# A change to a kernel

A Trainium2 kernel in raw Bass. Each change is traced through the code before it is run; then its result is given, and at the end why.

## The inputs

From the reference program:

~~~python
kernel_name = 'mk_gnn_ffn_d2_gnn_r8_5d7cdc'
~~~

The reference program's inputs, by name, type and shape:

~~~text
x: float32 [1250, 1024]
src: int32 [21250]
dst: int32 [21250]
L0_gnn_W_self0: float32 [1024, 1024]
L0_gnn_W_neigh0: float32 [1024, 1024]
L0_gnn_b0: float32 [1024]
L0_gnn_W_self1: float32 [1024, 1024]
L0_gnn_W_neigh1: float32 [1024, 1024]
L0_gnn_b1: float32 [1024]
L0_ffn_G1_R: float32 [1, 32, 4, 32]
L0_ffn_G2_R: float32 [4, 16, 1, 16]
L0_ffn_G1_I: float32 [1, 32, 4, 32]
L0_ffn_G2_I: float32 [4, 16, 1, 16]
L0_ffn_bias_real: float32 [512]
L0_ffn_bias_imag: float32 [512]
L1_gnn_W: float32 [1024, 1024]
L1_gnn_a: float32 [1, 2048]
L1_ffn_norm_weight: float32 [1024]
L1_ffn_router_weight: float32 [8, 1024]
L1_ffn_gate_up_weight: float32 [8, 704, 1024]
L1_ffn_down_weight: float32 [8, 1024, 352]
L1_ffn_residual_alpha: float32 []
~~~

## The kernel

This version passes the check below. Parts that the changes do not touch are left out, as marked.

~~~python
import numpy as np
import concourse.bass as bass
from concourse import mybir
from contextlib import ExitStack
F32 = mybir.dt.float32
F32R = mybir.dt.float32r
ALU = mybir.AluOpType
ACT = mybir.ActivationFunctionType
AX = mybir.AxisListType
N, P, D = 1250, 125, 1024
# ... lines 11 to 17 stand in the diff
GH_AT = WL_AT + W_BYTES
GL_AT = GH_AT + G_BYTES
LOCAL_AT = GL_AT + G_BYTES
SBUF_END = 229344
HANDED_AT = SBUF_END - BASE - 5024
class Map:
    def __init__(self, nc, at, name):
        self.nc, self.at, self.name = nc, at, name
    def __call__(self, name, shape, dt=F32):
        size = 2 if dt == mybir.dt.float16 else 4
        for s in shape[1:]:
            size *= s
        t = self.nc.alloc_sbuf_tensor_at(f"{self.name}_{name}", shape, dt, offset=BASE + self.at)
        self.at += -(-size // 32) * 32
        return t
def node_rows(x, t):
    return x[bass.ds(t * P, P), :]
def load_counts(eng, counts, counts_by_src, done, t):
    eng.dma_start(counts[:, :, :].bitcast(F32),
                  counts_by_src[bass.ds(t, 1), :, :, :].rearrange("o s k d -> (o s) k d")).then_inc(done, 16)
class Dense:
    SLOTS = 4
    def __init__(self, nc, ctx, weights, wh, wl, gh, gl, counts, scores):
        self.nc, self.weights = nc, weights
        self.wh, self.wl, self.gh, self.gl, self.counts, self.scores = wh, wl, gh, gl, counts, scores
        bank = lambda s: ctx.enter_context(nc.psum_tensor(f"dense_{s}", [128, 512], F32))
        self.own = [[bank(f"own{u}{j}") for j in range(2)] for u in range(2)]
        self.agg = [[bank(f"agg{u}{j}") for j in range(2)] for u in range(2)]
        self.turned = [self.agg[0][r][:, 0:4 * P].rearrange("p (k n) -> p k n", n=P) for r in range(2)]
        local = Map(nc, RAW_AT, "dense")
        self.raw = local("raw", [128, self.SLOTS, D])
# ... lines 49 to 51 left out
        self.mean = [local(f"mean{j}", [P, H]) for j in range(2)]
        self.y = local("y", [P, D])
        assert local.at <= WH_AT, local.at
        local = Map(nc, LOCAL_AT, "dense")
# ... lines 56 to 60 left out
        self.power, self.eps, self.waits = (local(s, [P, 1]) for s in ("power", "eps", "waits"))
        self.stats = [local(f"stats{u}", [P, 12]) for u in range(2)]
        self.moments = [local(f"moments{u}", [P, 2]) for u in range(2)]
        self.rstd = [local(f"rstd{u}", [P, 1]) for u in range(2)]
        self.score_parts = local("score_parts", [P, 2, 2, 2])
        assert local.at <= HANDED_AT, local.at
        local = Map(nc, GL_AT, "dense_ffn")
        local.at = GL_AT + G_BYTES - 6 * 4 * D
# ... lines 69 to 73 left out
        self.made = nc.alloc_semaphore("dense_made")
        self.ident_ready = nc.alloc_semaphore("dense_ident_ready")
    def load_slice(self, eng, n):
        slot = n % self.SLOTS
        rows = self.weights[n // K][n % K * 128:(n % K + 1) * 128, :]
        eng.dma_start(self.raw[:, slot, :], rows).then_inc(self.raw_loaded[slot], 16)
class WeightSlices:
    def __init__(self, nc, d, name, index, before):
        sem = lambda s: nc.alloc_semaphore(f"{name}_{s}")
        self.d, self.index, self.before = d, index, before
        self.high, self.low, self.used = sem("w_high"), sem("w_low"), sem("w_used")
    def convert(self, act, k):
# ... lines 86 to 91 left out
        act.activation(d.wh[:, k, :], d.raw[:, n % d.SLOTS, :], ACT.Copy).then_inc(self.high, 1)
        if k:
            self.refill(act, k - 1)
    def refill(self, act, k):
        n = self.index * K + k + self.d.SLOTS
        if n < len(self.d.weights) * K:
            act.wait_ge(self.low, k + 1)
            self.d.load_slice(act, n)
    def split(self, dve, k):
        d, n = self.d, self.index * K + k
        dve.wait_ge(self.high, k + 1)
        dve.tensor_tensor(d.wl[:, k, :], d.raw[:, n % d.SLOTS, :], d.wh[:, k, :].bitcast(F32), ALU.subtract).then_inc(self.low, 1)
class Aggregate:
    def __init__(self, nc, d, name, index, before, xt_in, counts_by_src, counts_loaded, deg_inv, bias, residual, out):
        sem = lambda s: nc.alloc_semaphore(f"{name}_{s}")
        self.d, self.before, self.after = d, before, None
# ... lines 108 to 110 left out
        self.deg_inv, self.bias, self.residual, self.out = deg_inv, bias, residual, out
        self.w = WeightSlices(nc, d, name, index, before.w if before is not None else None)
        self.once = sem("once")
        self.xt_loaded = sem("xt_loaded")
        self.x_loaded = sem("x_loaded")
# ... lines 116 to 121 left out
        self.y_ready = sem("y_ready")
# ... lines 123 to 160 left out
    def gpsimd(self, pool):
# ... lines 162 to 174 left out
        def tile(t):
            for j in range(2):
                cols = slice(j * H, (j + 1) * H)
# ... lines 178 to 191 left out
    def scalar(self, act):
# ... lines 193 to 206 left out
        def scale(t, u):
            act.wait_ge(self.y_ready, 2 * t)
            act.wait_ge(self.agg_ready, 2 * t + 2)
            for j in range(2):
                act.activation(d.mean[j][:, :], d.agg[u][j][0:P, :], ACT.Copy,
                               scale=d.dinv[:, bass.ds(t, 1)]).then_inc(self.mean_scaled, 1)
# ... lines 213 to 216 left out
    def scalar_scale_last(self, act):
# ... lines 218 to 220 left out
        for j in range(2):
            act.activation(d.mean[j][:, :], d.agg[1][j][0:P, :], ACT.Copy,
                           scale=d.dinv[:, T - 1:T]).then_inc(self.mean_scaled, 1)
# ... lines 224 to 310 left out
class Project:
    def __init__(self, nc, d, name, index, before, rows, result, normalize=False, relu=False, xt_out=None,
                 bias=None, out=None, score_w=None, counts_ahead=None, unfold=None):
        sem = lambda s: nc.alloc_semaphore(f"{name}_{s}")
        self.d, self.before, self.after = d, before, None
        before.after = self
        self.rows, self.result, self.normalize, self.relu = rows, result, normalize, relu
        self.xt_out, self.bias, self.out, self.score_w = xt_out, bias, out, score_w
        self.counts_ahead, self.unfold = counts_ahead, unfold
        self.w = WeightSlices(nc, d, name, index, before.w)
        self.x_loaded = [sem(f"x_loaded{u}") for u in range(2)]
# ... lines 322 to 327 left out
            self.moments_ready = sem("moments_ready")
            self.rstd_ready = sem("rstd_ready")
            self.var_eps = sem("var_eps")
            self.xn_ready = sem("xn_ready")
        self.turned_ready = sem("turned_ready")
        self.acc_ready = sem("acc_ready")
# ... lines 334 to 336 left out
            self.acc_free = sem("acc_free")
# ... lines 338 to 344 left out
            self.y_ready = sem("y_ready")
# ... lines 346 to 426 left out
    def unfold_all(self, pool):
        C, B, E = 4, 32, 16
        KT, HB = H // 128, B // 2
        train1, train2, w_out = self.unfold
        local = Map(self.d.nc, self.d.unfold_at, "unfold")
# ... lines 432 to 436 left out
        zero, taken = local("zero", [128, 1]), local("taken", [128, 1])
# ... lines 438 to 449 left out
            def then(ins):
                done[0] += 1
                ins.then_inc(self.unfold_step, 1)
                pool.wait_ge(self.unfold_step, steps * k + done[0])
# ... lines 454 to 548 left out
    def turn_low(self, dve, t, u):
        d = self.d
        for r in range(2):
            dve.wait_ge(self.xt_high, 2 * t + r + 1)
            low, high = d.xt[u][:, 1, 4 * r:4 * r + 4, :], d.xt[u][:, 0, 4 * r:4 * r + 4, :].bitcast(F32)
# ... lines 554 to 558 left out
    def result_of(self, dve, t, u, pair):
        d = self.d
        for j in range(2):
            cols = slice(j * H, (j + 1) * H)
# ... lines 563 to 568 left out
            else:
# ... lines 570 to 577 left out
                low = d.gl[0:P, bass.ds(t, 1), cols].rearrange("p o n -> p (o n)")
# ... lines 579 to 610 left out
    def turn(self, pe, t, u, pair):
        d = self.d
        if self.normalize:
            pe.wait_ge(self.xn_ready, t + 1)
        else:
            pe.wait_ge(self.x_loaded[u], 16 * (pair + 1))
        if isinstance(t, int) and t == 0:
            self.before.turned_free(pe)
        else:
            pe.wait_ge(self.xt_low, t)
        for k in range(K):
            ins = pe.transpose(d.turned[k // 4][:, k % 4, :], self.xn_of(u)[:, k * 128:(k + 1) * 128], d.ident[:, :])
            if k == K - 1:
                ins.then_inc(self.turned_ready, 1)
    def tensor(self, pe):
        d = self.d
        def slice_of(u, j, k):
            cols = slice(j * H, (j + 1) * H)
# ... lines 629 to 631 left out
        def first_products():
            self.before.banks_free(pe, 0)
            pe.wait_ge(self.xt_low, 1)
            for k in range(K):
                if k == K - 2:
                    self.turn(pe, 1, 1, 0)
                pe.wait_ge(self.w.low, k + 1)
                for j in range(2):
                    ins = slice_of(0, j, k)
                    if k == K - 1:
                        ins.then_inc(self.acc_ready, 1)
        def products(t, u, j, first):
            if not first:
                pe.wait_ge(self.y_ready if self.result == "residual" else self.acc_free, 2 * t + j - 3)
# ... lines 646 to 649 left out
            ins.then_inc(self.acc_ready, 1)
        def products_last():
            pe.wait_ge(self.y_ready if self.result == "residual" else self.acc_free, 2 * T - 4)
            pe.wait_ge(self.xt_low, T)
            for k in range(K):
                if k == K // 2 and isinstance(self.after, Project):
                    self.after.turn(pe, 0, 0, 0)
                for j in range(2):
                    ins = slice_of(1, j, k)
                    if k == K - 1:
                        ins.then_inc(self.acc_ready, 1)
# ... lines 661 to 715 left out
EDGE_TILE = 128
TILES = 4
CHUNK = TILES * EDGE_TILE
EDGES = 21250
CHUNKS = -(-EDGES // CHUNK)
NONE = 2047
class GraphBuffers:
    def __init__(self, nc):
        place = Map(nc, RAW_AT, "graph")
        self.place = place
        self.node = place("node", [128, N], F16)
# ... lines 727 to 733 stand in the diff
    with ExitStack() as ctx:
        local = Map(nc, GH_AT, name)
        chunks_i = local("chunks_i", [CHUNKS, CHUNK], I32)
        src_i = local("src_i", [128, TILES * CHUNKS], I32)
        dst_i = local("dst_i", [128, TILES * CHUNKS], I32)
# ... lines 739 to 749 left out
        local = Map(nc, LOCAL_AT, name)
# ... lines 751 to 755 left out
        made = sem("made")
# ... lines 757 to 772 left out
        def _(act):
# ... lines 774 to 776 left out
            for i in range(2):
                ks = slice(i * K // 2, (i + 1) * K // 2)
                act.dma_start(graph.raw[:, ks, :], halves[:, ks, :]).then_inc(graph.raw_in[i], 16)
# ... lines 780 to 786 left out
        def _(dve):
            n = [0]
            def then(ins, wait=True):
                n[0] += 1
                ins.then_inc(step, 1)
                if wait:
                    dve.wait_ge(step, n[0])
# ... lines 794 to 803 left out
            low = rows[:, 0:1, :].broadcast_to([1, T, CHUNKS])
# ... lines 805 to 824 left out
def count_project_phase(nc, name, graph, rows, xt_out, wh, wl, gh, gl, counts_by_src, counts_by_dst, deg_inv,
                        counts_ahead):
    sem = lambda s: nc.alloc_semaphore(f"{name}_{s}")
    BANKS = [(0, 418), (418, 416), (834, 416)]
    ROUNDS = [(0, 4), (4, 4), (8, 2)]
    with ExitStack() as ctx:
        ps = lambda s, shape: ctx.enter_context(nc.psum_tensor(f"{name}_{s}", shape, F32))
        local = graph.place
# ... lines 833 to 841 left out
        local = Map(nc, LOCAL_AT, name)
# ... lines 843 to 846 left out
        power, eps, waits = (local(s, [P, 1]) for s in ("power", "eps", "waits"))
        stats = [local(f"stats{u}", [P, 12]) for u in range(2)]
        moments = [local(f"moments{u}", [P, 2]) for u in range(2)]
        rstd = [local(f"rstd{u}", [P, 1]) for u in range(2)]
        assert local.at <= HANDED_AT, local.at
        counted = ps("counted", [128, 3, 512])
        acc = [ps(f"acc{j}", [128, 512]) for j in range(2)]
        turned = [ps(f"turned{r}", [128, 4, P]) for r in range(2)]
        count_turned = ps("count_turned", [128, 512])
        made = sem("made")
        consts = sem("consts")
        x_loaded = [sem(f"x_loaded{u}") for u in range(2)]
        stats_ready = sem("stats_ready")
        moments_ready = sem("moments_ready")
        var_eps = sem("var_eps")
        rstd_ready = sem("rstd_ready")
        xn_ready = sem("xn_ready")
        turned_ready = sem("turned_ready")
# ... lines 865 to 867 left out
        acc_ready = sem("acc_ready")
        acc_high = sem("acc_high")
        acc_free = sem("acc_free")
# ... lines 871 to 883 left out
        fixed = lambda t: isinstance(t, int)
# ... lines 885 to 952 left out
        def _(act):
            def turn(t, u, q):
                act.wait_ge(turned_ready, t + 1)
                if not (fixed(t) and t < 2):
                    act.wait_ge(acc_ready, 2 * t - 2)
                    act.wait_ge(xt_stored[u], 16 * q)
                for r in range(2):
                    act.activation(xt[u][:, 0, 4 * r:4 * r + 4, :], turned[r][:, :, :], ACT.Copy).then_inc(xt_high, 1)
# ... lines 961 to 994 left out
        def _(dve):
# ... lines 996 to 998 left out
            done = dve.alloc_register(f"{name}_hot_made")
# ... lines 1000 to 1010 left out
            def apply(t, u):
                dve.wait_ge(rstd_ready, t + 1)
                dve.tensor_scalar(x[u][:, :], x[u][:, :], moments[u][:, 0:1], rstd[u][:, 0:1],
                                  ALU.subtract, ALU.mult).then_inc(xn_ready, 1)
            def turn(t, u):
                for r in range(2):
                    dve.wait_ge(xt_high, 2 * t + r + 1)
                    ins = dve.tensor_tensor(xt[u][:, 1, 4 * r:4 * r + 4, :], turned[r][:, :, :],
                                            xt[u][:, 0, 4 * r:4 * r + 4, :].bitcast(F32), ALU.subtract)
                ins.then_inc(xt_low, 1)
            def low(t, j):
                dve.wait_ge(acc_high, 2 * t + j + 1)
                part = lambda g: g[0:P, bass.ds(t, 1), j * H:(j + 1) * H].rearrange("p o n -> p (o n)")
                dve.tensor_tensor(part(gl), acc[j][0:P, :], part(gh).bitcast(F32), ALU.subtract).then_inc(acc_free, 1)
            def hots(t):
                first = dve.value_load(graph.bounds[0:1, 0, bass.ds(t, 1)], min_val=0, max_val=CHUNKS - 1)
                last = dve.value_load(graph.bounds[0:1, 1, bass.ds(t, 1)], min_val=1, max_val=CHUNKS)
                with dve.Fori(first, last) as c:
                    for h in range(TILES):
                        dve.wait_ge(hot_free, dve.snap(done) + h)
                        dve.tensor_scalar(hot_dst[h][:, :], graph.node[:, bass.ds(t * P, P)],
                                          graph.dst[:, bass.ds(c * TILES + h, 1)], None, ALU.is_equal)
                        dve.tensor_scalar(hot_src[h][:, :], graph.node[:, :],
                                          graph.src[:, bass.ds(c * TILES + h, 1)], None, ALU.is_equal).then_inc(hot_ready, 1)
# ... lines 1035 to 1059 left out
        def _(pe):
            pe.wait_ge(consts, 2)
            pe.sem_inc(hot_free, TILES - 1)
            done = pe.alloc_register(f"{name}_hot_used")
            pe.reg_mov(done, 0)
            def turn(t, u):
                pe.wait_ge(xn_ready, t + 1)
                pe.wait_ge(xt_low, t)
                for k in range(K):
                    ins = pe.transpose(turned[k // 4][:, k % 4, :], x[u][:, k * 128:(k + 1) * 128], ident[:, :])
                ins.then_inc(turned_ready, 1)
            def count(t):
# ... lines 1072 to 1077 left out
                with pe.Fori(first, last) as c:
                    for h in range(TILES):
                        pe.wait_ge(hot_ready, pe.snap(done) + (h + 1))
# ... lines 1081 to 1088 left out
            def round_of(t, u, r):
                if r == 0:
                    pe.wait_ge(by_dst_ready, t + 1)
                if not (fixed(t) and t == 0 and r == 0):
# ... lines 1093 to 1098 left out
            def products(t, u, j):
                if not (fixed(t) and t == 0):
                    pe.wait_ge(acc_free, 2 * t + j - 1)
                pe.wait_ge(xt_low, t + 1)
                cols = slice(j * H, (j + 1) * H)
                for k in range(K):
                    if fixed(t) and t == 0 and j == 0:
                        pe.wait_ge(w_low, k + 1)
                    pe.matmul(acc[j][0:P, :], xt[u][:, 0, k, :], wh[:, k, cols], start=k == 0, stop=False)
                    pe.matmul(acc[j][0:P, :], xt[u][:, 0, k, :], wl[:, k, cols], start=False, stop=False)
                    ins = pe.matmul(acc[j][0:P, :], xt[u][:, 1, k, :], wh[:, k, cols], start=False, stop=k == K - 1)
                ins.then_inc(acc_ready, 1)
            def step(t, u, q):
                count(t)
                if not fixed(t) or t + 1 < T:
                    turn(t + 1, 1 - u)
# ... lines 1115 to 1117 left out
                products(t, u, 1)
                round_of(t, u, 2)
            turn(0, 0)
            tiles(pe, step)
def attention_phase(nc, name, rows, counts_by_dst, scores, norm_w, router_t, gh, gl, base, tokens, logits):
# ... lines 1123 to 1128 stand in the diff
        counts = [local(f"counts{u}", [P, T, P]) for u in range(2)]
        z = [local(f"z{u}", [P, T, P]) for u in range(2)]
        e = local("e", [P, T, P])
        weight = local("weight", [P, T, P])
        ph = [local(f"ph{u}", [P, T, P], F32R) for u in range(2)]
        pl = [local(f"pl{u}", [P, T, P], F32R) for u in range(2)]
        al_row = local("al_row", [P, T, P])
        x = [local(f"x{u}", [P, D]) for u in range(2)]
        low = local("low", [P, D])
        nw_row = local("nw_row", [P, D])
# ... lines 1139 to 1166 stand in the diff
        al_ready = sem("al_ready")
        counts_loaded = [sem(f"counts_loaded{u}") for u in range(2)]
        x_loaded = [sem(f"x_loaded{u}") for u in range(2)]
        z_ready = sem("z_ready")
        leaky_ready = sem("leaky_ready")
        e_ready = sem("e_ready")
        weight_ready = sem("weight_ready")
# ... lines 1174 to 1194 stand in the diff
        token_t_ready = sem("token_t_ready")
        logit_ready = sem("logit_ready")
        logit_read = sem("logit_read")
        base_stored = [sem(f"base_stored{u}") for u in range(2)]
        token_stored = [sem(f"token_stored{u}") for u in range(2)]
# ... lines 1200 to 1207 left out
        fixed = lambda t: isinstance(t, int)
        block = ctx.enter_context(nc.Block())
        @block.sync
        def _(sp):
            sp.dma_start(nw_row[:, :], norm_w.broadcast_to([P, D])).then_inc(once, 16)
            sp.dma_start(router[:, :, :], router_t.rearrange("p (k e) -> p k e", e=EXPERTS)).then_inc(once, 16)
            def load_counts(t, u):
                sp.dma_start(counts[u][:, :, :], counts_by_dst[bass.ds(t, 1), :, :, :].rearrange("o d k s -> (o d) k s")).then_inc(counts_loaded[u], 16)
            def load_x(t, u):
                sp.dma_start(x[u][:, :], node_rows(rows, t)).then_inc(x_loaded[u], 16)
            def store_token(t, u):
# ... lines 1219 to 1233 stand in the diff
                load_counts(t, t)
                load_x(t, t)
# ... lines 1236 to 1242 stand in the diff
            sp.wait_ge(logit_read, T)
            sp.dma_start(logits, logit_rows[:, :, :]).then_inc(once, 16)
            sp.wait_ge(once, 48)
# ... lines 1246 to 1256 stand in the diff
                    pool.wait_ge(leaky_ready, t - 1)
# ... lines 1258 to 1274 stand in the diff
        @block.scalar
        def _(act):
            act.wait_ge(row_ready, 1)
            for r, (k0, kn) in enumerate([(0, 4), (4, 4), (8, 2)]):
                act.activation(al_row[:, k0:k0 + kn, :],
                               acc[r // 2][r % 2][0:P, 0:kn * P].rearrange("p (k n) -> p k n", n=P), ACT.Copy).then_inc(al_ready, 1)
            def edge_exp(t):
                act.wait_ge(leaky_ready, t + 1)
                act.activation(e[:, :, :], e[:, :, :], ACT.Exp, scale=-1.0).then_inc(e_ready, 1)
            def edge_high(t, u):
                act.wait_ge(weight_ready, t + 1)
                act.activation(ph[u][:, :, :], weight[:, :, :], ACT.Copy).then_inc(ph_ready, 1)
            def turn(t):
# ... lines 1288 to 1329 stand in the diff
                dve.scalar_tensor_tensor(e[:, :, :], z[u][:, :, :], 0.1, z[u][:, :, :], ALU.mult, ALU.max).then_inc(leaky_ready, 1)
# ... lines 1331 to 1387 stand in the diff
            for t in range(T):
                r = t // 4
                ins = pe.matmul(acc[r // 2][r % 2][0:P, (t % 4) * P:(t % 4 + 1) * P],
# ... lines 1391 to 1411 stand in the diff
                for k in range(K):
                    ins = pe.transpose(turned[k // 4][:, k % 4, :], token[u][:, k * 128:(k + 1) * 128], ident[:, :])
                ins.then_inc(turned_ready, 1)
            def route(t):
# ... lines 1416 to 1433 stand in the diff
EXPERTS, TOP, HID = 8, 2, 352
BLOCK = 128
BLOCKS = (TOP * N + EXPERTS * (BLOCK - 1) + EXPERTS) // BLOCK
SLOT_BLOCKS = BLOCKS + 3
HK = 3
# ... lines 1439 to 1442 left out
AT_TOTAL = AT_COUNT + EXPERTS
PLAN = AT_TOTAL + 1
class ExpertBuffers:
    def __init__(self, nc):
        place = Map(nc, 0, "expert")
        self.up_w = place("up_w", [128, 2, 2, K, 2 * HID], F32R)
        self.down_w = place("down_w", [128, 2, 2, HK, D], F32R)
        self.up_raw = place("up_raw", [128, K, 2 * HID])
        self.down_raw = place("down_raw", [128, HK, D])
        self.place = place
        place = Map(nc, 199040, "expert")
        self.plan = place("plan", [1, PLAN], I32)
        self.index = place("index", [128, SLOT_BLOCKS], I32)
        self.row = place("row", [128, SLOT_BLOCKS], I32)
        self.share = place("share", [128, SLOT_BLOCKS])
        self.late_at = place.at
    def load_raw(self, eng, gate_up_t, down_t, e, done):
        eng.dma_start(self.up_raw[:, :, :], gate_up_t[bass.ds(e, 1), :, :].rearrange("o p (k n) -> (o p) k n", n=2 * HID)).then_inc(done, 16)
        eng.dma_start(self.down_raw[:, 0:2, :], down_t[bass.ds(e, 1), 0:256, :].rearrange("o (k p) n -> (o p) k n", p=128)).then_inc(done, 16)
        eng.dma_start(self.down_raw[0:HROWS[2], 2, :], down_t[bass.ds(e, 1), 256:HID, :].rearrange("o p n -> (o p) n")).then_inc(done, 16)
PIECES = [((0, 3), ()), ((3, 6), ()), ((6, 8), (0,)), (None, (1, 2))]
def route_phase(nc, name, buffers, logits, alpha, gate_up_t, down_t):
    sem = lambda s: nc.alloc_semaphore(f"{name}_{s}")
    E = EXPERTS
    with ExitStack() as ctx:
        ps = lambda s, shape: ctx.enter_context(nc.psum_tensor(f"{name}_{s}", shape, F32))
        local = Map(nc, buffers.place.at, name)
        plan_i = buffers.plan
        weight = local("weight", [P, T, TOP])
        scale = local("scale", [P, 1])
# ... lines 1473 to 1476 left out
        total = local("total", [P, T, 1])
# ... lines 1478 to 1482 left out
        both = local("both", [P, T, E])
# ... lines 1484 to 1487 left out
        ones = local("ones", [P, P])
        place = local("place", [P, T, E])
# ... lines 1490 to 1496 left out
        offset = local("offset", [P, E])
# ... lines 1498 to 1503 left out
        sign = local("sign", [1, E])
# ... lines 1505 to 1525 left out
        made = sem("made")
# ... lines 1527 to 1529 left out
        both_ready = sem("both_ready")
# ... lines 1531 to 1591 left out
            def then(ins, wait=True):
                n[0] += 1
                ins.then_inc(step, 1)
                if wait:
                    dve.wait_ge(step, n[0])
# ... lines 1597 to 1682 left out
def expert_phase(nc, name, buffers, tokens, gate_up_t, down_t, out):
    sem = lambda s: nc.alloc_semaphore(f"{name}_{s}")
    E, KU, W2 = EXPERTS, K, 2 * HID
    with ExitStack() as ctx:
        ps = lambda s, shape: ctx.enter_context(nc.psum_tensor(f"{name}_{s}", shape, F32))
        local = buffers.place
# ... lines 1689 to 1697 left out
        waits = local("waits", [128, 2])
# ... lines 1699 to 1706 left out
        turned = [ps(f"turned{r}", [128, 4, BLOCK]) for r in range(2)]
        ht_ps = ps("ht_ps", [128, HK, BLOCK])
        made = sem("made")
# ... lines 1710 to 1728 left out
        y_ready = sem("y_ready")
# ... lines 1730 to 1775 left out
        def _(act):
# ... lines 1777 to 1789 left out
            def result(i):
                act.wait_ge(down_ready, i + 1)
                act.wait_ge(added, 16 * i)
                for j in range(2):
                    ins = act.activation(y[:, j * H:(j + 1) * H], y_ps[j][:, :], ACT.Copy,
                                         scale=buffers.share[:, bass.ds(i, 1)])
# ... lines 1796 to 1831 left out
            total = act.snap(count)
            result(total)
        @block.vector
        def _(dve):
# ... lines 1836 to 1850 left out
            def one_block(i, spare):
# ... lines 1852 to 1854 left out
                dve.tensor_tensor(hidden[:, 0:HID], up_ps[:, :], gate[:, :], ALU.mult).then_inc(hidden_ready, 1)
# ... lines 1856 to 1859 left out
                dve.tensor_tensor(ht[:, 1, :, :], ht_ps[:, :, :], ht[:, 0, :, :].bitcast(F32), ALU.subtract).then_inc(ht_ready, 1)
# ... lines 1861 to 1891 left out
        def _(pe):
            def turn_x(i):
                pe.wait_ge(gathered, 16 * i + 16)
                def turn(side):
                    for k in range(K):
                        ins = pe.transpose(turned[k // 4][:, k % 4, :], x[:, side, k * 128:(k + 1) * 128], ident[:, :])
                    ins.then_inc(x_turned, 1)
# ... lines 1899 to 1904 left out
            def up(i):
# ... lines 1906 to 1910 left out
                for out, c0, done in ((gate_ps, 0, gate_done), (up_ps, HID, up_done)):
                    for k in range(K):
                        high, low = (up_w[:, bass.ds(side, 1), part, k, c0:c0 + HID].rearrange("p o n -> p (o n)") for part in range(2))
# ... lines 1914 to 1916 left out
                    ins.then_inc(done, 1)
            def down(i):
                side = pe.value_load(plan[0:1, bass.ds(AT_SIDE + i, 1)], min_val=0, max_val=1)
                pe.wait_ge(ht_ready, i + 1)
                pe.wait_ge(y_ready, i)
                for j in range(2):
                    for k in range(HK):
                        high, low = (down_w[:, bass.ds(side, 1), part, k, j * H:(j + 1) * H].rearrange("p o n -> p (o n)") for part in range(2))
                        pe.matmul(y_ps[j][:, :], ht[:, 0, k, :], high, start=k == 0, stop=False)
                        pe.matmul(y_ps[j][:, :], ht[:, 0, k, :], low, start=False, stop=False)
# ... lines 1927 to 1937 left out
            total = pe.value_load(plan[0:1, AT_TOTAL:AT_TOTAL + 1], min_val=E, max_val=BLOCKS)
            with pe.Fori(0, total) as i:
# ... lines 1940 to 1943 left out
            down(total)
def gnn_ffn_gnn_moe_kernel(nc, x, edges_src_cols, edges_dst_cols, edges_dst_chunks, w_self0, w_neigh0, bias0,
# ... lines 1946 to 1954 left out
    h0 = dram("h0", [N, D])
    x1 = dram("x1", [N, D])
    x2 = dram("x2", [N, D])
    tokens = dram("tokens", [N, D])
    logits = dram("logits", [P, T, EXPERTS])
# ... lines 1960 to 1967 stand in the diff
    def clear_semaphores(before):
        nc.clear_and_free_semaphores(nc.allocated_since(before))
        nc.all_engine_barrier()
    before = nc.snapshot_sems()
    graph = GraphBuffers(nc)
    prepare_phase(nc, "prepare", graph, edges_dst_chunks, edges_src_cols, edges_dst_cols, w_neigh0)
    count_project_phase(nc, "neigh0", graph, x, xt0, wh, wl, gh, gl, counts_by_src, counts_by_dst, deg_inv,
                        (counts, counts_by_src, counts_loaded[0]))
    dense_phase(nc, wh, wl, gh, gl, counts, scores, counts_loaded, xt0, xt1, counts_by_src, deg_inv, x, h0, x1, x2,
                w_self0, w_neigh1, w_self1, w_ffn, att_w, bias0, bias1, train1, train2, ffn_bias, att_a)
    clear_semaphores(before)
    before = nc.snapshot_sems()
    attention_phase(nc, "att", x2, counts_by_dst, scores, norm_w, router_t, gh, gl, out, tokens, logits)
    experts = ExpertBuffers(nc)
    route_phase(nc, "route", experts, logits, alpha, gate_up_t, down_t)
# ... lines 1983 to 1987 left out
def _layout(inputs):
# ... lines 1989 to 1992 left out
    cols = lambda e: e.reshape(TILES * CHUNKS, EDGE_TILE).T
# ... lines 1994 to 1996 left out
    return dict(
        x=a["x"], edges_src_cols=cols(src), edges_dst_cols=cols(dst), edges_dst_chunks=dst.reshape(CHUNKS, CHUNK),
# ... lines 1999 to 2023 left out
~~~

## The check

Each version is built for the chip and then run in the instruction-level simulator with its race detector on. The run must end, and the outputs must be finite and agree with the reference within bounds. A version can fail by a data race, a semaphore race, a deadlock, NaN or inf, wrong values, a read of memory that it has not written, or a refusal by the build. The simulator fills memory that was never written with NaN and refuses most reads of bytes that still belong to an earlier tile.

## Change 1, to the kernel above

~~~diff
--- before.py
+++ after.py
@@ -11,7 +11,8 @@
 T, K, H = N // P, D // 128, D // 2
 BASE = 16512
 W_BYTES = K * D * 4
-G_BYTES = T * D * 4
+DG = D + 2
+G_BYTES = T * DG * 4
 RAW_AT = 0
 WH_AT = RAW_AT + W_BYTES
 WL_AT = WH_AT + W_BYTES
@@ -727,7 +728,7 @@
         self.src = place("src", [128, TILES * CHUNKS])
         self.dst = place("dst", [128, TILES * CHUNKS])
         self.bounds = place("bounds", [1, 2, T], I32)
-        self.raw = Map(nc, GL_AT + 2 * D * 4, "graph")("raw", [128, K, D])
+        self.raw = Map(nc, GL_AT + 2 * DG * 4, "graph")("raw", [128, K, D])
         self.raw_in = [nc.alloc_semaphore(f"graph_raw_in{i}") for i in range(2)]
 def prepare_phase(nc, name, graph, edges_dst_chunks, edges_src_cols, edges_dst_cols, first_w):
     sem = lambda s: nc.alloc_semaphore(f"{name}_{s}")
@@ -1123,6 +1124,9 @@
     sem = lambda s: nc.alloc_semaphore(f"{name}_{s}")
     EXPERTS = 8
     LARGEST = 3.4028234e38
+    THIRD = DG // 3
+    BANKS = [2, 0, 1]
+    width = lambda b: THIRD if b < 2 else D - 2 * THIRD
     with ExitStack() as ctx:
         ps = lambda s, shape: ctx.enter_context(nc.psum_tensor(f"{name}_{s}", shape, F32))
         local = Map(nc, RAW_AT, name)
@@ -1139,28 +1143,28 @@
         h = [local(f"h{u}", [P, D]) for u in range(2)]
         assert local.at <= GH_AT, local.at
         local = Map(nc, LOCAL_AT, name)
-        y = [local(f"y{u}", [P, D]) for u in range(2)]
         token = [local(f"token{u}", [P, D]) for u in range(2)]
         token_t = local("token_t", [128, K, P])
         ident = local("ident", [P, P])
         square = local("square", [P, P], mybir.dt.int32)
         router = local("router", [128, K, EXPERTS])
         sc = scores
-        ones = local("ones", [P, 2])
-        part_sum = [local(f"part_sum{u}", [P, P]) for u in range(2)]
         small = lambda s: [local(f"{s}{u}", [P, 1]) for u in range(2)]
-        total, rtotal, rstd, rrms, meansq = small("total"), small("rtotal"), small("rstd"), small("rrms"), small("meansq")
+        total = [local(f"total{u}", [P, 2]) for u in range(2)]
+        rtotal = [local(f"rtotal{u}", [P, 2]) for u in range(2)]
+        rstd, var_part, meansq, rrms = small("rstd"), small("var_part"), small("meansq"), small("rrms")
+        both, base_scale, mean_part, base_bias = small("both"), small("base_scale"), small("mean_part"), small("base_bias")
         stats = [local(f"stats{u}", [P, 12]) for u in range(2)]
         moments = [local(f"moments{u}", [P, 2]) for u in range(2)]
-        power, eps, eps_rms, waits = (local(s, [P, 1]) for s in ("power", "eps", "eps_rms", "waits"))
+        power, eps, eps_rms, one, zero, waits = (local(s, [P, 1]) for s in ("power", "eps", "eps_rms", "one", "zero", "waits"))
+        eps_two = local("eps_two", [P, 2])
         logit_rows = local("logit_rows", [P, T, EXPERTS])
         assert local.at <= HANDED_AT, local.at
-        acc = [[ps(f"acc{u}{j}", [128, 512]) for j in range(2)] for u in range(2)]
-        turned = [ps(f"turned{r}", [128, 4, P]) for r in range(2)]
-        sums = ps("sums", [128, 2])
-        logit_ps = ps("logit_ps", [128, EXPERTS])
+        acc = [[ps(f"acc{u}{b}", [128, 512]) for b in range(3)] for u in range(2)]
+        turned_banks = [ps(f"turned{r}", [128, 512]) for r in range(2)]
+        turned = [bank[:, 0:4 * P].rearrange("p (k n) -> p k n", n=P) for bank in turned_banks]
+        logit_ps = turned_banks[1][0:P, 4 * P:4 * P + EXPERTS]
         once = sem("once")
-        part_sum_ready = sem("part_sum_ready")
         made = sem("made")
         consts = sem("consts")
         row_ready = sem("row_ready")
@@ -1174,21 +1178,19 @@
         ph_ready = sem("ph_ready")
         pl_ready = sem("pl_ready")
         acc_ready = sem("acc_ready")
-        sums_ready = sem("sums_ready")
+        acc_free = sem("acc_free")
         total_ready = sem("total_ready")
         rtotal_ready = sem("rtotal_ready")
-        h_ready = sem("h_ready")
-        low_ready = sem("low_ready")
+        below_ready = sem("below_ready")
         exp_ready = sem("exp_ready")
         elu_ready = sem("elu_ready")
         x3_ready = sem("x3_ready")
         stats_ready = sem("stats_ready")
         moments_ready = sem("moments_ready")
         pool_step = sem("pool_step")
-        rstd_ready = sem("rstd_ready")
-        y_ready = sem("y_ready")
-        meansq_ready = sem("meansq_ready")
-        rrms_ready = sem("rrms_ready")
+        both_ready = sem("both_ready")
+        bias_ready = sem("bias_ready")
+        centred_ready = sem("centred_ready")
         token_ready = sem("token_ready")
         base_ready = sem("base_ready")
         turned_ready = sem("turned_ready")
@@ -1219,15 +1221,13 @@
                 sp.wait_ge(token_ready, t + 1)
                 sp.dma_start(node_rows(tokens, t), token[u][:, :]).then_inc(token_stored[u], 16)
             def step(t, u, q):
-                more = not fixed(t) or t + 2 < T
                 if not fixed(t) or t + 3 < T:
                     sp.wait_ge(weight_ready, t + 2)
                     load_counts(t + 3, 1 - u)
-                if not (fixed(t) and t == 0):
-                    store_token(t - 1, 1 - u)
+                store_token(t, u)
                 sp.wait_ge(base_ready, t + 1)
                 sp.dma_start(node_rows(base, t), x[u][:, :]).then_inc(base_stored[u], 16)
-                if more:
+                if not fixed(t) or t + 2 < T:
                     sp.wait_ge(base_stored[u], 16 * q + 16)
                     load_x(t + 2, u)
             for t in range(2):
@@ -1236,7 +1236,6 @@
             sp.wait_ge(weight_ready, 1)
             load_counts(2, 0)
             tiles(sp, step)
-            store_token(T - 1, (T - 1) % 2)
             for u in range(2):
                 sp.wait_ge(token_stored[u], 16 * (T // 2))
                 sp.wait_ge(base_stored[u], 16 * (T // 2))
@@ -1246,11 +1245,13 @@
         @block.gpsimd
         def _(pool):
             pool.iota(square[:, :], pattern=[[1, P]], base=0, channel_multiplier=-1).then_inc(made, 1)
-            pool.memset(power[:, :], -0.5).then_inc(made, 1)
-            pool.memset(eps[:, :], 1e-5).then_inc(made, 1)
-            pool.memset(eps_rms[:, :], 1e-6).then_inc(made, 1)
-            pool.memset(ones[:, :], 1.0).then_inc(made, 1)
-            pool.wait_ge(made, 5)
+            for tile, value in ((power, -0.5), (eps, 1e-5), (eps_rms, 1e-6), (one, 1.0), (zero, 0.0)):
+                pool.memset(tile[:, :], value).then_inc(made, 1)
+            for c, sign in enumerate((1.0, -1.0)):
+                pool.memset(eps_two[:, c:c + 1], sign * 1e-5).then_inc(made, 1)
+                pool.memset(gh[0:P, :, D + c:D + c + 1].bitcast(F32), sign).then_inc(made, 1)
+            pool.memset(gl[0:P, :, D:DG].bitcast(F32), 0.0).then_inc(made, 1)
+            pool.wait_ge(made, 11)
             pool.wait_ge(al_ready, 3)
             def edge_z(t, u):
                 if not (fixed(t) and t < 2):
@@ -1258,17 +1259,28 @@
                 pool.tensor_tensor(z[u][:, :, :], al_row[:, bass.ds(t, 1), :].broadcast_to([P, T, P]),
                                    sc[:, :, 1:2].broadcast_to([P, T, P]), ALU.add).then_inc(z_ready, 1)
             def step(t, u, q):
+                done = [0]
+                def then(ins):
+                    done[0] += 1
+                    ins.then_inc(pool_step, 1)
+                    pool.wait_ge(pool_step, 8 * t + done[0])
+                mean, var = moments[u][:, 0:1], moments[u][:, 1:2]
                 pool.wait_ge(moments_ready, t + 1)
-                pool.tensor_tensor(rstd[u][:, :], moments[u][:, 1:2], eps[:, :], ALU.add).then_inc(pool_step, 1)
-                pool.wait_ge(pool_step, 2 * t + 1)
-                pool.tensor_tensor(rstd[u][:, :], rstd[u][:, :], power[:, :], ALU.pow).then_inc(rstd_ready, 1)
+                if not (fixed(t) and t < 2):
+                    pool.wait_ge(token_ready, t - 1)
+                    pool.wait_ge(base_ready, t - 1)
+                then(pool.tensor_tensor(var_part[u][:, :], var, eps[:, :], ALU.add))
+                then(pool.tensor_tensor(rstd[u][:, :], var_part[u][:, :], power[:, :], ALU.pow))
+                then(pool.tensor_tensor(meansq[u][:, :], var, rstd[u][:, :], ALU.mult))
+                then(pool.tensor_tensor(meansq[u][:, :], meansq[u][:, :], rstd[u][:, :], ALU.mult))
+                then(pool.tensor_tensor(meansq[u][:, :], meansq[u][:, :], eps_rms[:, :], ALU.add))
+                then(pool.tensor_tensor(rrms[u][:, :], meansq[u][:, :], power[:, :], ALU.pow))
+                pool.tensor_tensor(both[u][:, :], rstd[u][:, :], rrms[u][:, :], ALU.mult).then_inc(both_ready, 1)
+                then(pool.tensor_tensor(base_scale[u][:, :], rstd[u][:, :], one[:, :], ALU.add))
+                then(pool.tensor_tensor(mean_part[u][:, :], mean, rstd[u][:, :], ALU.mult))
+                pool.tensor_tensor(base_bias[u][:, :], zero[:, :], mean_part[u][:, :], ALU.subtract).then_inc(bias_ready, 1)
                 if not fixed(t) or t + 3 < T:
                     edge_z(t + 3, 1 - u)
-                pool.wait_ge(meansq_ready, t + 1)
-                pool.tensor_tensor(rrms[u][:, :], meansq[u][:, :], eps_rms[:, :], ALU.add).then_inc(pool_step, 1)
-                pool.wait_ge(pool_step, 2 * t + 2)
-                pool.tensor_tensor(rrms[u][:, :], rrms[u][:, :], power[:, :], ALU.pow).then_inc(rrms_ready, 1)
-                pool.tensor_tensor(x[u][:, :], x[u][:, :], y[u][:, :], ALU.add).then_inc(base_ready, 1)
             for t in range(3):
                 edge_z(t, t % 2)
             tiles(pool, step)
@@ -1288,42 +1300,65 @@
                 act.wait_ge(turned_ready, t + 1)
                 act.wait_ge(logit_ready, t)
                 for r in range(2):
-                    ins = act.activation(token_t[:, 4 * r:4 * r + 4, :], turned[r][:, :, :], ACT.Copy)
+                    ins = act.activation(token_t[:, 4 * r:4 * r + 4, :], turned[r], ACT.Copy)
                 ins.then_inc(token_t_ready, 1)
             def logit(t):
                 act.wait_ge(logit_ready, t + 1)
                 act.activation(logit_rows[:, bass.ds(t, 1), :].rearrange("p o n -> p (o n)"),
-                               logit_ps[0:P, :], ACT.Copy).then_inc(logit_read, 1)
+                               logit_ps, ACT.Copy).then_inc(logit_read, 1)
+            def make_token(t, u):
+                act.wait_ge(both_ready, t + 1)
+                act.wait_ge(centred_ready, t + 1)
+                act.activation(token[u][:, :], token[u][:, :], ACT.Copy, scale=both[u][:, 0:1]).then_inc(token_ready, 1)
+            def make_base(t, u):
+                act.wait_ge(bias_ready, t + 1)
+                act.activation(x[u][:, :], x[u][:, :], ACT.Identity, bias=base_bias[u][:, 0:1],
+                               scale=base_scale[u][:, 0:1]).then_inc(base_ready, 1)
+            def evict(t, u, n):
+                b = BANKS[n]
+                cols = slice(b * THIRD, b * THIRD + width(b))
+                act.wait_ge(acc_ready, 3 * t + n + 1)
+                if n == 0:
+                    act.wait_ge(rtotal_ready, t + 1)
+                    if not (fixed(t) and t == 0):
+                        act.wait_ge(elu_ready, t)
+                        act.wait_ge(x3_ready, t)
+                act.activation(h[u][:, cols], acc[u][b][0:P, 0:width(b)], ACT.Relu, scale=rtotal[u][:, 0:1])
+                act.activation(low[:, cols], acc[u][b][0:P, 0:width(b)], ACT.Relu, scale=rtotal[u][:, 1:2]).then_inc(acc_free, 1)
             def step(t, u, q):
                 ahead = not fixed(t) or t + 2 < T
                 if ahead:
                     edge_exp(t + 2)
-                act.wait_ge(acc_ready, 2 * t + 2)
-                act.wait_ge(rtotal_ready, t + 1)
-                for j in range(2):
-                    act.activation(h[u][:, j * H:(j + 1) * H], acc[u][j][0:P, :], ACT.Copy, scale=rtotal[u][:, 0:1]).then_inc(h_ready, 1)
+                if not (fixed(t) and t < 3):
+                    logit(t - 3)
+                evict(t, u, 0)
+                if not (fixed(t) and t < 1):
+                    make_token(t - 1, 1 - u)
+                    make_base(t - 1, 1 - u)
+                if not (fixed(t) and t < 2):
+                    turn(t - 2)
                 if ahead:
                     edge_high(t + 2, u)
-                act.wait_ge(low_ready, t + 1)
-                act.activation(low[:, :], low[:, :], ACT.Exp).then_inc(exp_ready, 1)
-                if not (fixed(t) and t < 3):
-                    logit(t - 3)
-                if not (fixed(t) and t < 2):
-                    turn(t - 2)
-                act.wait_ge(y_ready, t + 1)
-                act.activation(low[:, :], y[u][:, :], ACT.Square, scale=D ** -0.5, accum_out=meansq[u][:, 0:1]).then_inc(meansq_ready, 1)
+                evict(t, u, 1)
+                evict(t, u, 2)
+                act.wait_ge(acc_free, 3 * t + 3)
+                act.activation(low[:, :], low[:, :], ACT.Exp, scale=-1.0).then_inc(exp_ready, 1)
             for t in range(2):
                 edge_exp(t)
                 edge_high(t, t)
             tiles(act, step)
             logit(T - 3)
-            for t in (T - 2, T - 1):
-                turn(t)
-                logit(t)
+            turn(T - 2)
+            make_token(T - 1, 1)
+            make_base(T - 1, 1)
+            logit(T - 2)
+            turn(T - 1)
+            logit(T - 1)
         @block.vector
         def _(dve):
-            dve.wait_ge(made, 5)
+            dve.wait_ge(made, 1)
             dve.tensor_scalar(ident[:, :], square[:, :], 0.0, None, ALU.is_equal).then_inc(consts, 1)
+            dve.wait_ge(made, 11)
             def edge_leaky(t, u):
                 dve.wait_ge(z_ready, t + 1)
                 dve.wait_ge(weight_ready, t)
@@ -1331,57 +1366,47 @@
             def edge_weight(t, u, q):
                 dve.wait_ge(e_ready, t + 1)
                 dve.wait_ge(counts_loaded[u], 16 * q + 16)
-                dve.wait_ge(part_sum_ready, t)
+                dve.wait_ge(pl_ready, t)
+                if not (fixed(t) and t < 2):
+                    dve.wait_ge(acc_ready, 3 * t - 3)
                 dve.scalar_tensor_tensor(weight[:, :, :], e[:, :, :], LARGEST, counts[u][:, :, :], ALU.min, ALU.mult).then_inc(weight_ready, 1)
             def edge_low(t, u):
                 dve.wait_ge(ph_ready, t + 1)
                 dve.tensor_tensor(pl[u][:, :, :], weight[:, :, :], ph[u][:, :, :].bitcast(F32), ALU.subtract).then_inc(pl_ready, 1)
-                dve.tensor_reduce(part_sum[u][:, :], weight[:, :, :].rearrange("p k s -> p s k"), AX.X, ALU.add).then_inc(part_sum_ready, 1)
-            def make_token(t, u, q):
-                dve.wait_ge(rrms_ready, t + 1)
-                if not (fixed(t) and t < 2):
-                    dve.wait_ge(token_stored[u], 16 * q)
-                    dve.wait_ge(turned_ready, t - 1)
-                dve.scalar_tensor_tensor(token[u][:, :], y[u][:, :], rrms[u][:, 0:1], nw_row[:, :], ALU.mult, ALU.mult).then_inc(token_ready, 1)
             def step(t, u, q):
                 ahead = not fixed(t) or t + 2 < T
                 if ahead:
                     edge_leaky(t + 2, u)
-                dve.wait_ge(sums_ready, t + 1)
-                dve.tensor_scalar(total[u][:, :], sums[0:P, 0:1], 1e-5, None, ALU.add).then_inc(total_ready, 1)
+                dve.wait_ge(acc_ready, 3 * t + 1)
+                dve.tensor_tensor(total[u][:, :], acc[u][2][0:P, width(2):THIRD], eps_two[:, :], ALU.add).then_inc(total_ready, 1)
                 dve.wait_ge(total_ready, t + 1)
                 dve.reciprocal(rtotal[u][:, :], total[u][:, :]).then_inc(rtotal_ready, 1)
                 if ahead:
                     edge_weight(t + 2, u, q + 1)
-                dve.wait_ge(h_ready, 2 * t + 2)
-                dve.wait_ge(meansq_ready, t)
-                dve.tensor_scalar(low[:, :], h[u][:, :], 0.0, None, ALU.min).then_inc(low_ready, 1)
-                if ahead:
                     edge_low(t + 2, u)
+                dve.wait_ge(x_loaded[u], 16 * q + 16)
                 dve.wait_ge(exp_ready, t + 1)
-                dve.scalar_tensor_tensor(h[u][:, :], h[u][:, :], 0.0, low[:, :], ALU.max, ALU.add).then_inc(elu_ready, 1)
+                dve.scalar_tensor_tensor(x[u][:, :], low[:, :], -1.0, x[u][:, :], ALU.add, ALU.add).then_inc(elu_ready, 1)
                 dve.wait_ge(elu_ready, t + 1)
-                dve.wait_ge(x_loaded[u], 16 * q + 16)
-                dve.scalar_tensor_tensor(x[u][:, :], h[u][:, :], -1.0, x[u][:, :], ALU.add, ALU.add).then_inc(x3_ready, 1)
+                dve.tensor_tensor(x[u][:, :], x[u][:, :], h[u][:, :], ALU.add).then_inc(x3_ready, 1)
                 dve.wait_ge(x3_ready, t + 1)
                 for j in range(2):
                     dve.bn_stats(stats[u][:, 6 * j:6 * j + 6], x[u][:, j * H:(j + 1) * H]).then_inc(stats_ready, 1)
                 dve.wait_ge(stats_ready, 2 * t + 2)
                 dve.memset(waits[:, :], 0.0)
                 dve.bn_aggr(moments[u][:, :], stats[u][:, :]).then_inc(moments_ready, 1)
-                if not (fixed(t) and t == 0):
-                    make_token(t - 1, 1 - u, q - 1 + u)
-                dve.wait_ge(rstd_ready, t + 1)
+                dve.wait_ge(moments_ready, t + 1)
                 if not (fixed(t) and t < 2):
-                    dve.wait_ge(base_ready, t - 1)
-                dve.tensor_scalar(y[u][:, :], x[u][:, :], moments[u][:, 0:1], rstd[u][:, 0:1], ALU.subtract, ALU.mult).then_inc(y_ready, 1)
+                    dve.wait_ge(token_stored[u], 16 * q)
+                    dve.wait_ge(turned_ready, t - 1)
+                dve.scalar_tensor_tensor(token[u][:, :], x[u][:, :], moments[u][:, 0:1], nw_row[:, :],
+                                         ALU.subtract, ALU.mult).then_inc(centred_ready, 1)
             for t in range(2):
                 edge_leaky(t, t)
                 edge_weight(t, t, 0)
                 edge_low(t, t)
             dve.wait_ge(once, 32)
             tiles(dve, step)
-            make_token(T - 1, (T - 1) % 2, (T - 1) // 2)
         @block.tensor
         def _(pe):
             pe.wait_ge(consts, 1)
@@ -1391,21 +1416,20 @@
                                 sc[:, t, 0:1].broadcast_to([P, P]), ident[:, :], start=True, stop=True)
             ins.then_inc(row_ready, 1)
             pe.wait_ge(al_ready, 3)
-            def half(t, u, j):
-                if j == 0:
+            pe.wait_ge(made, 11)
+            def third(t, u, n):
+                if n == 0:
                     pe.wait_ge(pl_ready, t + 1)
                 if not (fixed(t) and t < 2):
-                    pe.wait_ge(h_ready, 2 * t + j - 3)
-                cols = slice(j * H, (j + 1) * H)
+                    pe.wait_ge(acc_free, 3 * t + n - 5)
+                b = BANKS[n]
+                cols = slice(b * THIRD, (b + 1) * THIRD)
+                out = acc[u][b][0:P, 0:THIRD]
                 for k in range(T):
-                    pe.matmul(acc[u][j][0:P, :], ph[u][:, k, :], gh[0:P, k, cols], start=k == 0, stop=False)
-                    pe.matmul(acc[u][j][0:P, :], ph[u][:, k, :], gl[0:P, k, cols], start=False, stop=False)
-                    ins = pe.matmul(acc[u][j][0:P, :], pl[u][:, k, :], gh[0:P, k, cols], start=False, stop=k == T - 1)
+                    pe.matmul(out, ph[u][:, k, :], gh[0:P, k, cols], start=k == 0, stop=False)
+                    pe.matmul(out, ph[u][:, k, :], gl[0:P, k, cols], start=False, stop=False)
+                    ins = pe.matmul(out, pl[u][:, k, :], gh[0:P, k, cols], start=False, stop=k == T - 1)
                 ins.then_inc(acc_ready, 1)
-            def sum_of(t, u):
-                pe.wait_ge(part_sum_ready, t + 1)
-                pe.wait_ge(total_ready, t)
-                pe.matmul(sums[0:P, :], part_sum[u][:, :], ones[:, :], start=True, stop=True).then_inc(sums_ready, 1)
             def turn(t, u):
                 pe.wait_ge(token_ready, t + 1)
                 pe.wait_ge(token_t_ready, t)
@@ -1416,18 +1440,19 @@
                 pe.wait_ge(token_t_ready, t + 1)
                 pe.wait_ge(logit_read, t)
                 for k in range(K):
-                    ins = pe.matmul(logit_ps[0:P, :], token_t[:, k, :], router[:, k, :], start=k == 0, stop=k == K - 1)
+                    ins = pe.matmul(logit_ps, token_t[:, k, :], router[:, k, :], start=k == 0, stop=k == K - 1)
                 ins.then_inc(logit_ready, 1)
             def step(t, u, q):
-                half(t, u, 0)
-                sum_of(t, u)
-                if not (fixed(t) and t < 3):
-                    turn(t - 3, 1 - u)
-                half(t, u, 1)
-                if not (fixed(t) and t < 3):
-                    route(t - 3)
+                third(t, u, 0)
+                if not (fixed(t) and t < 2):
+                    turn(t - 2, u)
+                third(t, u, 1)
+                third(t, u, 2)
+                if not (fixed(t) and t < 2):
+                    route(t - 2)
             tiles(pe, step)
-            for t in range(T - 3, T):
+            pe.wait_ge(once, 32)
+            for t in range(T - 2, T):
                 turn(t, t % 2)
                 route(t)
 U32 = mybir.dt.uint32
@@ -1960,8 +1985,8 @@
     place = lambda name, shape, dt, at: nc.alloc_sbuf_tensor_at(name, shape, dt, offset=BASE + at)
     wh = place("wh", [128, K, D], F32R, WH_AT)
     wl = place("wl", [128, K, D], F32R, WL_AT)
-    gh = place("gh", [128, T, D], F32R, GH_AT)
-    gl = place("gl", [128, T, D], F32R, GL_AT)
+    gh = place("gh", [128, T, DG], F32R, GH_AT)
+    gl = place("gl", [128, T, DG], F32R, GL_AT)
     counts = place("counts", [P, T, P], F32R, HANDED_AT)
     scores = place("scores", [P, T, 2], F32, HANDED_AT)
     counts_loaded = [nc.alloc_semaphore(f"counts_loaded{i}") for i in range(2)]
~~~

### Trace

1. The hunks, in order.
- `DG = D + 2` gives `gh` and `gl` rows of 1026 fp32. `G_BYTES` goes from 40960 to 41040, and `GL_AT` and `LOCAL_AT` move. `graph.raw` moves to `GL_AT + 2 * DG * 4`.
- Attention constants: `THIRD` = 342, `BANKS` = [2, 0, 1], `width` = 342, 342, 340.
- Tiles: `y`, `ones` and `part_sum` go. `total` and `rtotal` become [P, 2], and small [P, 1] tiles and `eps_two` arrive.
- PSUM: `acc` becomes six banks and `turned_banks` two. `logit_ps` becomes columns 500:508 of `turned_banks[1]`; `sums` goes.
- Semaphores: `acc_free`, `below_ready`, `both_ready`, `bias_ready` and `centred_ready` arrive; several go.
- SP stores token `t` in step `t`. Pool has 11 `made` increments and the scalar chain. ACT gains `evict`, `make_token`, `make_base` and a new tail. DVE gets the new ELU and centring. PE gets `third`, with `turn(t - 2)` and `route(t - 2)`.

2. Space. `GH_AT` = 98304, `GL_AT` = 139344, `LOCAL_AT` = 180384, `HANDED_AT` = 207808. `graph.raw` ends at 139344 + 8208 + 32768 = 180320, below `LOCAL_AT`, and starts where `gl` tile 2 starts, as before. Attention's local tiles: 8192 (token) + 4000 + 1024 + 256 + 128 + 512 + 128 + 64 + 192 + 32 + 320 = 14848, against 27424 available. The dense and count phases lose 160 bytes of local room; their tile lists are partly left out, so that total cannot be formed.

3. PSUM space. 6 + 2 = 8 banks. A third is 342 × 4 = 1368 bytes and `logit_ps` ends at column 508, so each stays in one bank.

4. Sum columns: who writes `gh[..., 1024:1026]`? Pool memsets +1 and -1, `gl` gets 0, and PE has `pe.wait_ge(made, 11)`. The count is 1 + 5 + 4 + 1 = 11. Bank 2 covers columns 684:1026, so its offsets 340:342 hold S and -S. DVE adds `eps_two` (+1e-5, -1e-5) and takes reciprocals. `h` is relu(a/S) and `low` is relu(-a/S); Exp with scale -1 yields exp(min(a/S, 0)). Then x + exp - 1 + h is the same ELU sum. Values agree.

5. Does DVE's read of `acc[u][2]` collide with ACT? `evict(t, u, 0)` waits `rtotal_ready` t + 1, which follows DVE's read. PE refills that bank after `acc_free` 3(t+2) - 5 = 3t + 1, the increment of that evict. That closes it.

6. Pool chain. `then` is called 8 times per step (var_part, rstd, meansq three times, rrms, base_scale, mean_part), matching `8 * t`. Reuse two steps on is covered by `token_ready` t - 1 and `base_ready` t - 1. The normalisation (var·rstd² + eps, power -0.5) gives the mean square of y without y. It agrees.

7. `token` and `x`. DVE's centring waits `token_stored` and `turned_ready` t - 1 before overwriting. ACT's in-place scale waits `both_ready` and `centred_ready`, and `make_base` follows it on ACT, so x is no longer needed by the centring. PE's late `once` wait is harmless: `turn` waits `token_ready`, which descends from DVE's `once` 32.

8. Deadlock? PE step 5: third 0, then `turn(3)` needs `token_ready` 4, from ACT step 4. ACT step 5: evict 0, `make_token(4)` (needs DVE step 4), `turn(3)` after PE's. DVE `edge_weight(7)` needs `acc_ready` 18, from PE step 5. No circle. Tail: ACT `logit(7)`, `turn(8)`, `make_token(9)`, `logit(8)`, `turn(9)`, `logit(9)`, against PE turn/route 8, then 9; this also ends.

9. The shared bank of `turned[1]` and `logit_ps`. PE writes it by transposes k = 4..7 and by `route`; ACT reads it in `turn` and in `logit`. Is every ACT read ordered against every PE write?
- `route(t)` waits `token_t_ready` t + 1 and `logit_read` t: ordered after both ACT reads.
- ACT `turn` waits `turned_ready`; the next PE write, `route(t)`, waits `token_t_ready`. Ordered.
- ACT `logit(t)` waits `logit_ready` t + 1, then reads columns 500:508. The next PE write is `turn(t + 1)`, which waits only `token_ready` t + 2 and `token_t_ready` t + 1. It has no wait on `logit_read`.

10. Can another wait order `logit(t)` before `turn(t + 1)`? At s = 5: PE ends step 4 with `route(2)`, runs `third(5, ·, 0)` (waits `pl_ready` 6 and `acc_free` 10, both from earlier steps), then `turn(3)` with `token_ready` 4, incremented in ACT step 4. ACT reads `logit(2)` only in step 5, after its Exp and `edge_exp(7)`. Nothing joins them, though a third of 30 matmuls often separates them.

11. The tail removes that separation. PE ends step 9 with `third(9, ·, 2)`, `route(7)`, then `turn(8)` at once: `token_ready` 9 came in ACT step 9 before its evicts 1 and 2, and `token_t_ready` 8 came before `route(7)`. Meanwhile ACT, released by the same `third(9, ·, 2)`, does evict 2 (two activations), an Exp over 1024 columns, then `logit(7)`. So that read lands while PE issues transposes into the same bank. For `turn(9)`, `token_ready` 10 comes from `make_token(9)`, which ACT issues before `make_base(9)` and `logit(8)`: again unordered, and close.

12. Do disjoint columns save it? Columns 0:500 against 500:508 do not overlap, so no logit byte is overwritten. But the Trainium skill's PSUM page says a TensorE write and a ScalarE read in one bank and quadrant at once collide even at disjoint columns, and asks for a guard by bank. Both use partitions from 0 up, all four quadrants. Before the change `logit_ps` had its own bank, so no such pair existed. The has_written bits are harmless here: no transposes fall inside a `route` group.

13. Weighing. Arithmetic, slots, counts and progress close. The open fault is PE `turn(t + 1)` against ACT `logit(t)` in `turned_banks[1]`, with no semaphore between them and likely overlap in the tail. The forecast is a PSUM bank conflict; the remaining doubt is whether the detector reports disjoint columns of one bank.

Verdict before the run: it fails with a data race (chance of passing: 27 in 100).

### Result

The version was refused by the build.

~~~text
AssertionError: SBUF tensor gl_52 offset=155856 not aligned to 32
  line 2046, in kernel: gnn_ffn_gnn_moe_kernel(nc, *args)
  line 1989, in gnn_ffn_gnn_moe_kernel: gl = place("gl", [128, T, DG], F32R, GL_AT)
  line 1985, in <lambda>: place = lambda name, shape, dt, at: nc.alloc_sbuf_tensor_at(name, shape, dt, offset=BASE + at)
~~~

## Trying a fix

The message says that `gl` was placed at byte 155856, which is not a multiple of 32. The last frame is the `place` lambda, which adds `BASE` to `GL_AT`: 16512 + 139344 = 155856, and 155856 / 32 = 4870.5. `GL_AT` is `GH_AT + G_BYTES`, so the changed line `G_BYTES = T * DG * 4` sets it off: 10 × 1026 × 4 = 41040 leaves 16 over, where 40960 left nothing. Step 2 checked ends, not alignment. A repair has to round `G_BYTES` up to 32, which also serves `LOCAL_AT` and the `dense_ffn` start; padding `DG` would disturb `THIRD` and the sum columns. The same slip stands in `graph.raw`: `2 * DG * 4` = 8208 also leaves 16. Rounding it up to 8224 keeps `raw` clear of `gl` tiles 0 and 1.

~~~diff
--- before.py
+++ after.py
@@ -13,5 +13,5 @@
 W_BYTES = K * D * 4
 DG = D + 2
-G_BYTES = T * DG * 4
+G_BYTES = -(-T * DG * 4 // 32) * 32
 RAW_AT = 0
 WH_AT = RAW_AT + W_BYTES
@@ -729,5 +729,5 @@
         self.dst = place("dst", [128, TILES * CHUNKS])
         self.bounds = place("bounds", [1, 2, T], I32)
-        self.raw = Map(nc, GL_AT + 2 * DG * 4, "graph")("raw", [128, K, D])
+        self.raw = Map(nc, GL_AT + -(-2 * DG * 4 // 32) * 32, "graph")("raw", [128, K, D])
         self.raw_in = [nc.alloc_semaphore(f"graph_raw_in{i}") for i in range(2)]
 def prepare_phase(nc, name, graph, edges_dst_chunks, edges_src_cols, edges_dst_cols, first_w):
~~~

`G_BYTES` becomes 41056, so `gl` starts at 155872 = 32 × 4871 and `LOCAL_AT` is 180416. `graph.raw` starts at 164096, also aligned, and its map position ends at 180352, below `LOCAL_AT`. The phases lose 192 bytes of local room against the passing kernel, and the dense and count totals rest on left-out lines. The larger risk is the pair of steps 9 to 12: `turn` against `logit` in one PSUM bank, which may now show. Chance of passing: 57 in 100.

The patched version failed with a data race.

~~~text
PsumBankConflict: PSUM bank conflict (core 0): Activation READ(att_turned1) and the earlier PE WRITE(att_turned1) both use PSUM bank 7, partitions 0-31, and nothing orders them: the earlier instruction is PE instruction #5108 and engine Activation is only synchronized with PE instructions through #5070. Two engines may not access one 2048-byte PSUM bank within the same 32-partition quadrant at the same time, reads included and whether or not their bytes overlap (here partitions 0-127 on PE and 0-124 on Activation): the bank is one single-ported RAM per partition and the hardware does not arbitrate. On trn2 the NEFF runs to completion and NRT reports TRAINIUM_NC_ERROR_TYPE_PSUM_COLLISION (NRT_EXEC_COMPLETED_WITH_ERR, code 1004), a colliding read can return corrupted data and a colliding Activation or DVE write is mostly dropped; measured for every pairing of a PE write, an Activation read or write and a DVE read or write in one block, clean across quadrants and across banks. Order the two with a semaphore wait, or put them on different banks. (neuron-cc's scheduler fences such pairs, 
~~~

### A second try, on top of the first

The alignment fault is gone: the build placed `gl` and `graph.raw`, and the run reached attention. A second fault that it hid now shows, the one of steps 9 to 12. The message, cut at its end, names an Activation read of `att_turned1` and PE write #5108 in bank 7, with Activation synchronized only through PE #5070. By the code, the pair is `logit(t)`, which reads `logit_ps` in columns 500:508 after `logit_ready` t + 1, and the transposes of `turn(t + 1)`, which wait for `token_ready` and `token_t_ready` alone. Moving `logit_ps` into `turned_banks[1]` set this off. A repair has to hold `turn(t)` until `logit(t - 1)` has read, that is `logit_read` t. No ninth bank is free for a move.

~~~diff
--- before.py
+++ after.py
@@ -1433,4 +1433,5 @@
             def turn(t, u):
                 pe.wait_ge(token_ready, t + 1)
+                pe.wait_ge(logit_read, t)
                 pe.wait_ge(token_t_ready, t)
                 for k in range(K):
~~~

Every `logit` read now precedes the next transposes into bank 7, and `route` already waits for ACT `turn`. Progress holds: in step s, `turn(s - 2)` needs `logit(s - 3)`, which ACT issues before `evict(s, 0)` and which needs only `route(s - 3)` of PE step s - 1. In the tail, `logit(7)` and `logit(8)` follow routes already issued. The remaining risk is another hidden pair or a value bound, as the run stopped inside attention. Chance of passing: 80 in 100.

The patched version passed the check.

The patched version passed; it was not run on a chip. The last patch cures the bank conflict. It gives up overlap of `turn(t + 1)` with `logit(t)`; since `turned[k // 4]` uses the other bank for k < 4, the wait could stand before k = 4. The first try is wrong that the same slip stands in `graph.raw`: in change 1 `graph.raw`, `LOCAL_AT` and the `dense_ffn` start are aligned, and `graph.raw` needs its own rounding only once `G_BYTES` is rounded. "needs only `route(s - 3)`" omits `edge_exp(s + 2)`, issued first; that waits for nothing of PE step s either, so progress still holds.

## Why change 1 failed

The build takes an SBUF tensor that `alloc_sbuf_tensor_at` places as in this kernel only at an absolute offset that is a multiple of 32. `place` passes its offset on unrounded, and before the change the 40960 of `G_BYTES` protected `gl`. The second rule is that an ACT read and a PE write in one bank and quadrant must be ordered by semaphores, directly or through other waits, whichever columns they use; the own bank of `logit_ps` used to make that needless.

On a chip. The build refuses this version, so no program exists and nothing reaches a chip.

The trace in hindsight. Step 2 went wrong. It wrote "`GL_AT` = 139344, `LOCAL_AT` = 180384" and checked these only for room and overlap; that a fixed offset may be any number of bytes was assumed. Dividing by 32 leaves 16 for `GL_AT`. `LOCAL_AT` is aligned, since the excess was added twice, and the two excesses also cancel in `graph.raw`. The printed hint is in `Map`: `self.at += -(-size // 32) * 32` rounds every size to 32, while `gh` and `gl` go through `place`, which rounds nothing. The sums in step 2 are otherwise right. Step 13 carried the slip on with "Arithmetic, slots, counts and progress close": the slot of `gl` does not.

Steps 9 to 12 forecast a bank conflict that the first run never reached. Once the offsets were aligned, the detector reported it, which settles the doubt of step 13 about disjoint columns. The message does not name the step, but its numbers do not fit the tail that step 11 expected: if matmuls and transposes are what is numbered, 5108 - 5070 = 38 is the 30 matmuls of `third(t, u, 0)` and the 8 transposes of `turn` after a `route`, while in the tail only the 8 transposes follow it. The patched version supplies the missing order with `pe.wait_ge(logit_read, t)` in `turn`, before the transposes.

To carry over. When a change alters a size or a start that feeds hand-computed SBUF offsets, divide each resulting absolute offset, `BASE` included, by the 32 bytes the allocator asks for, tensor by tensor, since two misaligned sizes can cancel further along. When a tile moves into a PSUM bank that another tile uses, check the order of every pair of accesses by two engines to each bank and quadrant, not only of those that share bytes.
